# A change to a kernel

A Trainium2 kernel in raw Bass. Each change is traced through the code before it is run; then its result is given, and at the end why.

## The inputs

From the reference program:

~~~python
kernel_name = 'mk_metaformer_d2_conv_nchw128_r4_c515b0'
~~~

The reference program's inputs, by name, type and shape:

~~~text
x: float32 [4, 32, 28, 28]
L0_conv_w_shift1: float32 [32, 32, 1, 1]
L0_conv_w_add1: float32 [32, 32, 1, 1]
L0_conv_bn1_gamma: float32 [32]
L0_conv_bn1_beta: float32 [32]
L0_conv_bn1_mean: float32 [32]
L0_conv_bn1_var: float32 [32]
L0_conv_w_shift2: float32 [32, 32, 3, 3]
L0_conv_w_add2: float32 [32, 32, 3, 3]
L0_conv_bn2_gamma: float32 [32]
L0_conv_bn2_beta: float32 [32]
L0_conv_bn2_mean: float32 [32]
L0_conv_bn2_var: float32 [32]
L0_ffn_ffn_w1: float32 [33, 19, 32, 128]
L0_ffn_ffn_b1: float32 [33, 19, 128]
L0_ffn_ffn_w2: float32 [33, 19, 128, 32]
L0_ffn_ffn_b2: float32 [33, 19, 32]
L0_ffn_wq: float32 [33, 19, 32, 32]
L0_ffn_wk: float32 [33, 19, 32, 32]
L0_ffn_wv: float32 [33, 19, 32, 32]
L0_ffn_wo: float32 [33, 19, 32, 32]
L0_ffn_attn_mask: bool [33, 19]
L0_ffn_ffn_mask: bool [33, 19]
L1_conv_w1: float32 [32, 32, 3, 3]
L1_conv_b1: float32 [32]
L1_conv_w2: float32 [32, 32, 3, 3]
L1_conv_b2: float32 [32]
L1_conv_s_in: float32 [1]
L1_conv_s_a1: float32 [1]
L1_conv_s_a2: float32 [1]
L1_ffn_sigma: float32 [16]
L1_ffn_phi: float32 [1024, 16]
L1_ffn_M_u: float32 [4, 3, 32, 32]
L1_ffn_M_phi_plus: float32 [4, 16, 32, 32]
L1_ffn_M_phi_minus: float32 [4, 16, 32, 32]
L1_ffn_log_weights: float32 [4]
L1_ffn_gumbel: float32 [4]
~~~

## The kernel

This version passes the check below. Parts that the changes do not touch are left out, as marked.

~~~python
from contextlib import ExitStack, contextmanager
import concourse.bass as bass
from concourse import mybir
F32 = mybir.dt.float32
BF16 = mybir.dt.bfloat16
I32 = mybir.dt.int32
U32 = mybir.dt.uint32
U8 = mybir.dt.uint8
ALU = mybir.AluOpType
ACT = mybir.ActivationFunctionType
AX = mybir.AxisListType
ds = bass.ds
P = 128
NIMG, C, SIDE = 4, 32, 28
T = SIDE * SIDE
QU = T // 4
HT = T // 2
HROWS = SIDE // 2
PS_ = SIDE + 2
PADF = 904
NB, NOPS, HID = 33, 19, 128
# ... lines 22 to 24 left out
QT, NQ = 112, 7
NK = 16
NPH = T // 2
LE, LO = NPH + 127, NPH + 128
MAGIC = 12582912.0
SCALE = float(C) ** -0.5
SEGS = [(0, 49, 3), (49, 98, 2), (98, 196, 1), (196, 392, 0)]
PC = dict(g=0, be=2, mu=4, va=6, cb=8, sc=10, lw=13, gu=17, sg=21, n=25)
_c, CC = 0, {}
for _n, _w in (("bones", 128), ("vsel", 32), ("spread", 512), ("eps5", 1), ("eps6", 1), ("head", 0), ("ident", 128), ("nident", 128), ("sel1", 256), ("sel2", 256), ("corr", 128),
               ("perm", 128), ("zero", 128), ("ones", 128), ("dsel", 128), ("dmask", 1),
               ("iota", 4), ("blk4", NB), ("opw", NOPS)):
# ... lines 37 to 72 stand in the diff
    with e.Fori(0, STEPS[0]):
        with e.If(e.snap(code, min_val=0, max_val=4 * NB + 7) > 0):
            with e.Fori(0, STEPS[1]):
                with e.If(e.snap(code, min_val=0, max_val=4 * NB + 7) > 0):
# ... lines 77 to 83 left out
def build(nc, x, par, con, ws1, wa1c, wa1r, ws2, wa2c, wa2r, amt, fmt, fwa, fwb, aw,
          cw1, cw2, phe, pho, mpp, mpm, mu, out):
    with ExitStack() as ctx:
        def sb(name, shape, dt=F32):
            return ctx.enter_context(nc.sbuf_tensor(name, shape, dt))
# ... lines 89 to 111 stand in the diff
        W1R = sb("W1R", [P, HID + 1]); W1B = sb("W1B", [P, 4, HID]); W2S = sb("W2S", [P, C + 1])
# ... lines 113 to 129 stand in the diff
            a = CC[name]
            return CON[0:rows, a:a + (w or P)]
        def par_(name, i=0, w=1):
            return PAR[:, PC[name] + i:PC[name] + i + w]
        def half(ap, h):
            return ap[:, h * HT:(h + 1) * HT]
        def quarter(ap, q):
            return ap[:, q * QU:(q + 1) * QU]
        def rows(ap, h, dh=0, dw=0):
            v = ap[:, 0:PS_ * PS_].rearrange("p (a b) -> p a b", a=PS_)
            return v[:, h * HROWS + dh:h * HROWS + dh + HROWS, dw:dw + SIDE]
        def bank(b, w=HT, rows_=slice(0, P)):
# ... lines 142 to 158 stand in the diff
            "wmx_part wmx_rows wmx_row wmx_bc q_sc q_chain cq_chain cq_done x2_ready q_xin cc_done cv_relu cv_q x3_ready "
            "wexp w_soft w_chain sg_ready d_chain d_ready ar_done ut_done ut_ready urv_ready u_done uev_act uev_dve mix_done y_ready stored"
        ).split()}
        ctx.enter_context(nc.allow_non_contiguous_dma("weights' rows are short"))
        block = ctx.enter_context(nc.Block())
# ... lines 164 to 176 stand in the diff
            sp.dma_start(MPM[:, :, :], mpm).then_inc(s["mst_in"], 16)
            for b in range(NIMG):
                sp.dma_start(MUR[32 * b:32 * b + 32, :, :], mu).then_inc(s["mst_in"], 16)
# ... lines 180 to 185 stand in the diff
            raw = sp.alloc_register("sp_raw")
            sp.load(raw, KINT[0:1, 0:1], bass_reorder=False)
            sp.reg_mov(code, sp.snap(raw) & (OPW - 1))
            chosen = sp.alloc_register("sp_chosen")
            sp.reg_mov(chosen, 1)
            with active_steps(sp, code) as c:
# ... lines 192 to 205 left out
                sp.sem_inc(s["sp_woke"], 1)
# ... lines 207 to 210 left out
            sp.dma_start(out, Y1[:, :]).then_inc(s["stored"], 16)
            sp.wait_ge(s["stored"], 16)
        @block.gpsimd
        def _(g):
            hd = CC["head"]
# ... lines 216 to 227 stand in the diff
                chain += 1
                ins.then_inc(s["d_chain"], 1)
                g.wait_ge(s["d_chain"], chain)
            g.wait_ge(s["mst_in"], 16 * 6)
# ... lines 232 to 251 left out
            g.wait_ge(s["cw_in"], 32)
            cq = 0
            def qlink(ins):
                nonlocal cq
                cq += 1
                ins.then_inc(s["cq_chain"], 1)
                g.wait_ge(s["cq_chain"], cq)
            for i, (src, dst) in enumerate(((CW1, CQ1), (CW2, CQ2))):
                qlink(g.tensor_scalar(src[:, :], src[:, :], QS[:, 2 + i:3 + i], -128.0, ALU.mult, ALU.max))
                qlink(g.tensor_scalar(src[:, :], src[:, :], 127.0, MAGIC, ALU.min, ALU.add))
                g.tensor_scalar(dst[:, :], src[:, :], -MAGIC, None, ALU.add).then_inc(s["cq_done"], 1)
# ... lines 263 to 280 stand in the diff
                for h in range(2):
                    a.wait_ge(s["ln_cent"], 2 * k + h + 1)
                    a.activation(half(SQ, h), half(XC, h), ACT.Square).then_inc(s["ln_sq"], 1)
# ... lines 284 to 330 stand in the diff
            norm(1, "eps5")
            a.wait_ge(s["decided"], 1)
# ... lines 333 to 395 left out
            for i in range(2):
                for h in range(2):
                    a.wait_ge(s["cc_done"], 2 * i + h + 1)
                    a.activation(half(SQ, h), bank(4 + h), ACT.Relu, bias=QS[:, 10 + i:11 + i],
                                 scale=QS[:, 8 + i:9 + i]).then_inc(s["cv_relu"], 1)
            norm(3, "eps5")
            a.wait_ge(s["zeroed"], 6)
            for h in range(2):
                a.wait_ge(s["ln_out"], 6 + h + 1)
                lo = h * HT
                a.activation(URV[:, 1024 - lo - HT:1024 - lo], UPZ[:, 2 + lo + HT - 1:2 + lo - 1:-1],
                             ACT.Copy).then_inc(s["urv_ready"], 1)
            a.wait_ge(s["ut_done"], 1)
            a.activation(UT[:, 0:4, :], PS[:, 4, 0:512].rearrange("p (i m) -> p i m", i=4), ACT.Copy).then_inc(s["ut_ready"], 1)
            for u in range(0, 64, 2):
                a.wait_ge(s["u_done"], u + 1)
                if u >= 8:
                    a.wait_ge(s["mix_done"], u // 4 - 1)
                a.activation(UEV[:, u % 8, :], bank(u % 6), ACT.Copy).then_inc(s["uev_act"], 1)
# ... lines 415 to 420 stand in the diff
                    v.tensor_tensor(half(XC, h), half(src, h), bank(h), ALU.subtract).then_inc(s["ln_cent"], 1)
                v.wait_ge(s["ln_sd"], k + 1)
                v.reciprocal(RSC[:, :], SDC[:, :]).then_inc(s["ln_rs"], 1)
                for h in range(2):
                    v.wait_ge(s["ln_bc"], 2 * k + h + 1)
                    v.tensor_tensor(dst(h), half(XC, h), bank(h), ALU.mult).then_inc(s["ln_out"], 1)
            nw = 0
            def wl(ins):
                nonlocal nw
                nw += 1
# ... lines 431 to 437 stand in the diff
            wl(v.tensor_scalar(WSM[:, 4:8], WSM[:, 0:4], WSM[:, 13:14], None, ALU.subtract))
            v.memset(WSM[:, 16:24], -1.0).then_inc(s["bn_chain"], 1)
            v.wait_ge(s["x_in"], 16)
# ... lines 441 to 478 stand in the diff
                nonlocal nk
                nk += 1
                ins.then_inc(s["key_chain"], 1)
# ... lines 482 to 509 left out
            v.wait_ge(s["cw_in"], 32)
            v.tensor_reduce(WMX[:, 0:1], CW1[:, :], AX.X, ALU.max, apply_absolute_value=True).then_inc(s["wmx_part"], 1)
            v.tensor_reduce(WMX[:, 1:2], CW2[:, :], AX.X, ALU.max, apply_absolute_value=True).then_inc(s["wmx_part"], 1)
            v.wait_ge(s["wexp"], 1)
            v.wait_ge(s["con_in"], 16)
            wl(v.reciprocal(WSM[:, 14:15], WSM[:, 12:13]))
            wl(v.tensor_scalar(WSM[:, 16:20], WSM[:, 8:12], WSM[:, 14:15], None, ALU.mult))
            wl(v.max(MX8[:, :], WSM[:, 16:24]))
            wl(v.max_index(WIX[:, :], MX8[:, :], WSM[:, 16:24]))
            wl(v.tensor_copy(WSM[:, 15:16], WIX[:, 0:1]))
# ... lines 520 to 572 stand in the diff
            norm(1, X1, lambda h: half(H, h))
            def decide(count):
                v.wait_ge(s["row_done"], count)
                row = PS[0:1, 6, 0:NOPS]
# ... lines 577 to 595 left out
            with active_steps(v, code) as c:
# ... lines 597 to 645 left out
                with v.If((c & 2) > 0):
# ... lines 647 to 652 left out
                    for u in range(1, 8, 2):
                        v.wait_ge(s["ffn_h1"], k * 8 + (u + 1))
                        v.tensor_scalar(HIDT[:, u, :], bank(u % 4), B1S, 0.0, ALU.add, ALU.max).then_inc(s["hid_dve"], 1)
                    v.wait_ge(s["ffn_out"], k * 2 + 2)
                    v.tensor_scalar(half(H, 1), bank(5), B2S, None, ALU.add).then_inc(s["ffn_h"], 1)
# ... lines 658 to 663 left out
                v.reg_mov(code, v.snap(code) & (OPW - 1))
            norm(2, X, lambda h: half(XN, h))
# ... lines 666 to 672 stand in the diff
                v.tensor_scalar(rows(XQP, h, 1, 1), grid(half(SD, h)), -MAGIC, None, ALU.add).then_inc(s["q_xin"], 1)
            for h in range(2):
                v.wait_ge(s["cv_relu"], h + 1)
                hold(half(SQ, h), QS[:, 5:6], 0.0, 255.0, half(XC, h))
                v.tensor_scalar(rows(HQP, h, 1, 1), grid(half(XC, h)), -MAGIC, None, ALU.add).then_inc(s["cv_q"], 1)
            for h in range(2):
# ... lines 679 to 681 left out
                v.scalar_tensor_tensor(half(X1, h), half(RS, h), par_("sc", 2), half(X, h), ALU.mult, ALU.add).then_inc(s["x3_ready"], 1)
# ... lines 683 to 698 left out
        def _(t):
            def mm(out_, lhsT, rhs, start=True, stop=True):
                return t.matmul(out_, lhsT, rhs, start=start, stop=stop, skip_group_check=True)
# ... lines 702 to 704 left out
            def spread(h, to):
                for q in (2 * h, 2 * h + 1):
                    last = mm(PS[:, to + h, QU * (q % 2):QU * (q % 2) + QU], con_("spread", 512)[:, P * q:P * q + P], RSC[:, :])
                return last
            def norm(k, src, ready=None):
# ... lines 710 to 716 left out
                for q in range(4):
                    t.wait_ge(s["ln_sq"], 2 * k + q // 2 + 1)
                    last = mm(PS[32 * q:32 * q + 32, 2, 0:QU], con_("vsel", C), quarter(SQ, q))
                last.then_inc(s["ln_var"], 1)
# ... lines 721 to 723 left out
                    spread(h, 0).then_inc(s["ln_bc"], 1)
            t.wait_ge(s["idle_src"], 1)
# ... lines 726 to 781 stand in the diff
                mm(PS[0:1, 6, 0:32], H[:, 0:1], con_("ident", 32)).then_inc(s["row_done"], 1)
                keep_warm(WARM["choice"])
# ... lines 784 to 791 left out
            with active_steps(t, code) as c:
                keep_warm(WARM["weights"])
                with t.If((c & 1) > 0):
# ... lines 795 to 800 left out
                    for j in range(NQ):
                        last = mm(PS[0:QT, 6 + j // 4, P * (j % 4):P * (j % 4) + P], H[:, QT * j:QT * j + QT], W4B[:, 2, :])
                    last.then_inc(s["v_proj"], 1)
                    t.wait_ge(s["keys_done"], k + 1)
                    def scores(b, j):
# ... lines 806 to 812 left out
                        for h in range(2):
                            last = mm(PS[0:QT, pr + h, 0:HT], KEYS[:, QT * j:QT * j + QT], half(QZ[:, b, :], h))
                        last.then_inc(s["st_done"], 1)
                    def maxima_transposed(b):
                        t.wait_ge(s["top_step"], k * 24 + (6 * b + 6))
                        for j in range(NQ):
                            last = mm(PS[0:QT, 2 + j // 4, QT * (j % 4):QT * (j % 4) + QT], TOP[0:QT, QT * j:QT * j + QT],
                                      con_("ident", QT, QT))
                        last.then_inc(s["top_tr"], 1)
                    def maxima_spread(b):
# ... lines 823 to 828 left out
                        for lo in (0, 112, 224, 336, 392, 448, 560, 672):
                            j, h = lo // QT, lo // HT
                            n = min(QT * (j + 1), HT if lo < HT else T) - lo
                            last = mm(PS[0:QT, 4 + h, lo - HT * h:lo - HT * h + n], SMX[0:QT, j:j + 1].to_broadcast([QT, QT]),
                                      con_("nident", QT, QT)[:, lo - QT * j:lo - QT * j + n])
                        last.then_inc(s["mrow_done"], 1)
                    def weigh(b, pair):
# ... lines 836 to 841 left out
                        for h in range(2):
                            for w in range(2):
                                for e in range(2):
                                    j = 2 * pair + e
                                    if j < NQ:
                                        q = 64 * w + 32 * e
                                        last = mm(PS[q:q + 32, 6 + h, 0:HT],
# ... lines 849 to 874 left out
                    for b in range(NIMG):
                        for q in range(4):
                            last = mm(PS[32 * q:32 * q + 32, 4, 0:QU], con_("dsel")[:, 32 * b:32 * b + 32], quarter(AE[b], q),
                                      b == 0, b == 3)
                    last.then_inc(s["att_den"], 1)
                    for h in range(2):
                        for b in range(NIMG):
                            last = mm(PS[32 * b:32 * b + 32, h, 0:HT], W4B[:, 3, 0:C], half(AE[b], h))
# ... lines 883 to 980 left out
    con = np.zeros((P, CC["n"]), np.float32)
# ... lines 982 to 985 left out
    for c8 in range(8):
# ... lines 987 to 990 left out
        cg, b, c8 = r // 32, (r // 8) % 4, r % 8
# ... lines 992 to 1019 left out
    par = np.zeros((P, PC["n"]), np.float32)
# ... lines 1021 to 1029 left out
    ws2 = i["L0_conv_w_shift2"].reshape(C, C, 9).transpose(1, 2, 0)
# ... lines 1031 to 1046 left out
        "wa1c": np.tile(i["L0_conv_w_add1"].reshape(C, C).T, (NIMG, 1)),
        "wa1r": i["L0_conv_w_add1"].reshape(C, C)[co_of_r],
        "ws2": ws2r,
        "wa2c": np.tile(wa2.transpose(1, 2, 0).reshape(C, 9 * C), (NIMG, 1)),
# ... lines 1051 to 1071 left out
~~~

## The check

Each version is built for the chip and then run in the instruction-level simulator with its race detector on. The run must end, and the outputs must be finite and agree with the reference within bounds. A version can fail by a data race, a semaphore race, a deadlock, NaN or inf, wrong values, a read of memory that it has not written, or a refusal by the build. The simulator fills memory that was never written with NaN and refuses most reads of bytes that still belong to an earlier tile.

## Change 1, to the kernel above

~~~diff
--- before.py
+++ after.py
@@ -37,36 +37,14 @@
     CC[_n] = _c
     _c += _w
 CC["n"] = _c
-def on_scalar(c8, cg):
-    return (c8 + 2 * cg) % 8 in (0, 3, 6) or (c8, cg) == (5, 0)
-RG = 3
-DVE_BY = [0]
-ACT_BY = [0]
-for _c8 in range(8):
-    _a = sum(on_scalar(_c8, _g) for _g in range(4))
-    ACT_BY.append(ACT_BY[-1] + _a)
-    DVE_BY.append(DVE_BY[-1] + 4 - _a)
-KINDS = ((0, 1, 1, 0, 0, 0, 2), (0, 1, 1, 2, 1, 0, 0), (1, 0, 1, 0, 0, 2, 1), (2, 0, 0, 1, 1, 1, 0))
-def _row_plan():
-    units = []
-    for cg in range(4):
-        on_act = [c8 for c8 in range(8) if on_scalar(c8, cg)]
-        on_dve = [c8 for c8 in range(8) if not on_scalar(c8, cg)]
-        acts = [(c8, (dw,)) for dw in range(3) for c8 in on_act]
-        pairs = [(c8, (0, 1)) for c8 in on_dve[:3]]
-        ones = [(c8, (2,)) for c8 in on_dve[:3]] + [(c8, (dw,)) for dw in range(3) for c8 in on_dve[3:]]
-        units.append([(acts, ones, pairs)[KINDS[cg][p % 7]].pop(0) for p in range(21)])
-    return [[units[cg][p] for cg in range(4)] for p in range(21)]
-PLAN = _row_plan()
-GROUPS = len(PLAN)
-assert GROUPS % RG == 0
-DVE_ROW = [0]
-ACT_ROW = [0]
-for _units in PLAN:
-    _a = sum(on_scalar(_u[0], _g) for _g, _u in enumerate(_units))
-    ACT_ROW.append(ACT_ROW[-1] + _a)
-    DVE_ROW.append(DVE_ROW[-1] + 4 - _a)
-PAIRS = sum(len(_u[1]) == 2 for _units in PLAN for _u in _units)
+def on_scalar(c8, cg=0):
+    return c8 in (1, 4, 6)
+RG = 5
+CQ = 8
+NG = CQ + 9 * CQ
+ON_ACT = [on_scalar(g % CQ) for g in range(NG)]
+ACT_UPTO = [sum(ON_ACT[:g]) for g in range(NG + 1)]
+DVE_UPTO = [g - a for g, a in enumerate(ACT_UPTO)]
 @contextmanager
 def active_steps(e, code):
     assert STEPS[0] * STEPS[1] * STEPS[2] >= NB
@@ -89,23 +67,30 @@
         def sem(name):
             return ctx.enter_context(nc.semaphore(name))
         PS = ctx.enter_context(nc.psum_tensor("PS", [P, 8, 512], F32))
-        X = sb("X", [P, T]); XN = sb("XN", [P, T]); XC = sb("XC", [P, T]); SQ = sb("SQ", [P, T])
-        SD = sb("SD", [P, T]); RS = sb("RS", [P, T]); SDC = sb("SDC", [P, QU]); RSC = sb("RSC", [P, QU]); Y1 = sb("Y1", [P, T])
-        H1P = sb("H1P", [P, PADF]); Y2P = sb("Y2P", [P, PADF])
+        X = sb("X", [P, T]); XN = sb("XN", [P, T])
+        TMP = sb("TMP", [P, NIMG * PS_ * PS_])
+        XC, SQ, SD, RS = (TMP[:, n * T:n * T + T] for n in range(4))
+        SDC = sb("SDC", [P, QU]); RSC = sb("RSC", [P, QU]); Y1 = sb("Y1", [P, T])
+        H1P = sb("H1P", [P, PADF]); S2P = sb("S2P", [P, PADF])
+        Y2R = TMP[:, :].rearrange("p (b t) -> p b t", b=NIMG)
         X1 = sb("X1", [P, T]); HSUM = sb("H", [P, PS_ * SIDE]); H = HSUM[:, 0:T]
-        arena = sb("arena", [P, 2 * NQ * T])
-        RING = arena[:, 0:4 * RG * T].rearrange("p (n t) -> p n t", n=4 * RG)
+        pool_ = sb("pool_", [P, 2 * NQ * T + NK * (NPH + 1)])
+        RING = pool_[:, 0:RG * NIMG * T].rearrange("p (n b t) -> p n b t", n=RG, b=NIMG)
+        arena = pool_[:, 0:2 * NQ * T]
+        HO = pool_[:, 2 * NQ * T:].rearrange("p (k t) -> p k t", k=NK)
         SCR = arena[:, :].rearrange("p (n t) -> p n t", n=2 * NQ)
         HIDT = arena[:, 0:4 * T].rearrange("p (n t) -> p n t", n=8)
         UEV = arena[:, 0:4 * T].rearrange("p (n t) -> p n t", n=8)
-        HE = sb("HE", [P, NK, NPH]); HO = sb("HO", [P, NK, NPH + 1])
+        HE = sb("HE", [P, NK, NPH])
         QZ = sb("QZ", [P, 4, T])
+        Y1R = QZ
         PAR = sb("PAR", [P, PC["n"]]); CON = sb("CON", [P, CC["n"]])
-        WS1 = sb("WS1", [P, P]); WA1 = sb("WA1", [P, C]); WA1R = sb("WA1R", [P, C])
-        WS2 = sb("WS2", [P, 9, P]); WA2 = sb("WA2", [P, 9 * C]); WA2R = sb("WA2R", [P, 9 * C])
+        WS1 = sb("WS1", [P, P]); DMK = sb("DMK", [P, 1]); CORRN = sb("CORRN", [P, C])
+        WA1 = sb("WA1", [P, CQ]); WA1R = sb("WA1R", [P, C])
+        WS2 = sb("WS2", [P, 9, P]); WA2 = sb("WA2", [P, 9 * CQ]); WA2R = sb("WA2R", [P, 9 * C])
         BN = sb("BN", [P, 24])
         AMT = sb("AMT", [P, NOPS * NB], U8); FMT = sb("FMT", [P, NOPS * NB], U8)
-        AMF = XC[:, 0:NOPS * NB]; KEYT = sb("KEYT", [P, NOPS * NB])
+        AMF = HSUM[:, 0:NOPS * NB]; KEYT = sb("KEYT", [P, NOPS * NB])
         LOOK = sb("LOOK", [P, NOPS * NB]); NEXT = sb("NEXT", [P, NOPS]); CAND = sb("CAND", [P, NOPS]); MX8 = sb("MX8", [P, 8])
         KMAX = sb("KMAX", [P, 1]); PREV = sb("PREV", [P, 1])
         KINT = sb("KINT", [P, 1], I32); PINT = sb("PINT", [P, 1], I32)
@@ -113,17 +98,19 @@
         B1S = W2S[:, C:C + 1]; B2S = W1R[:, HID:HID + 1]
         W4R = sb("W4R", [P, 4, C]); W4B = sb("W4B", [P, 4, P])
         VT = sb("VT", [P, NQ, P]); SMX = sb("SMX", [P, NQ])
+        XS9 = Y1
+        UT = WS2[:, 0:8, :]
         KEYS = Y1; TOP = SD
         AE = [X, XN, XC, SQ]
         CW1 = sb("CW1", [P, 9 * P]); CW2 = sb("CW2", [P, 9 * P])
         CQ1 = sb("CQ1", [P, 9 * P], BF16); CQ2 = sb("CQ2", [P, 9 * P], BF16)
         XQP = H1P[:, 0:PADF // 2].bitcast(BF16); HQP = H1P[:, PADF // 2:PADF].bitcast(BF16)
+        WS1N = CQ2[:, 0:2 * C].bitcast(F32)
+        WS2N = CQ1[:, 0:9 * 2 * C].bitcast(F32).rearrange("p (k m) -> p k m", k=9)
         WMX = sb("WMX", [P, 2]); WRW = sb("WRW", [P, 2]); QS = sb("QS", [P, 24])
         MPP = sb("MPP", [P, 4, P]); MPM = sb("MPM", [P, 4, P]); MSC = sb("MSC", [P, 4, P])
         ASEG = sb("ASEG", [P, 2, 4, P]); MUR = sb("MUR", [P, 4, 96]); MUS = sb("MUS", [P, 4, 96])
         MUB = sb("MUB", [P, 12, P]); WSM = sb("WSM", [P, 48]); WIX = sb("WIX", [P, 8], U32)
-        UT = WS2[:, 0:8, :]
-        XS9 = RS
         UPZ = CW1[:, 0:2 + 1024]
         URV = CW2[:, 0:1024]
         def con_(name, w=None, rows=P):
@@ -142,17 +129,23 @@
             return PS[rows_, b, 0:w]
         def score_banks(b, j):
             return 0 if b and j == 0 else 2 * ((j + 1) % 2)
-        def window(dh, dw):
-            return Y2P[:, ds(dh * PS_ + dw, SIDE * PS_)].rearrange("p (a b) -> p a b", b=PS_)[:, :, 0:SIDE]
+        def window(tap):
+            v = Y2R.rearrange("p b (r c) -> p b r c", r=PS_)
+            return v[:, :, tap // 3:tap // 3 + SIDE, tap % 3:tap % 3 + SIDE]
+        def inner(b0, h, n=2):
+            v = Y2R.rearrange("p b (r c) -> p b r c", r=PS_)
+            return v[:, b0:b0 + n, 1 + h * HROWS:1 + h * HROWS + HROWS, 1:1 + SIDE]
         def grid(ap):
             return ap.rearrange("p (a b) -> p a b", b=SIDE)
-        SEL = {True: con_("sel1", 256).rearrange("p (c m) -> p c m", c=8),
-               False: con_("sel2", 256).rearrange("p (c m) -> p c m", c=8)}
+        SEL = {True: con_("sel1", 256).rearrange("p (c m) -> p c m", c=CQ),
+               False: con_("sel2", 256).rearrange("p (c m) -> p c m", c=CQ)}
+        def by_image(src, n, c0=0, w=None):
+            return [(slice(32 * b, 32 * b + 32), bass.AP(src.tensor, c0 + 8 * n * b, [[32 * n, 4], [n, 8], [1, w or n]])) for b in range(NIMG)]
         s = {n: sem(n) for n in (
-            "sp_woke idle_src x_low_in x_in par_in con_in wa1_in w_a_in sum_in mask_in ws2_in cw_in strip_in mst_in "
+            "sp_woke idle_src corr_in ws_rep x_low_in x_in par_in con_in wa1_in w_a_in sum_in mask_in ws2_in cw_in strip_in mst_in "
             "ln_mean ln_cent ln_sq ln_var ln_sd ln_rs ln_bc ln_out con_head "
-            "bn_sd bn_ready bn_chain pads zeroed c1_done y1_ready ring_free dve_unit pair_part act_unit adder_done "
-            "h1_ready c2_done y2_ready xs9_ready xs9_chain h2_ready perm_done x1_tmp x1_ready "
+            "bn_sd bn_ready bn_chain pads zeroed c1_done y1_ready ring_free dve_unit act_unit adder_done "
+            "h1_ready c2_done y2_ready s2_done s2_ready xs9_ready xs9_chain h2_ready x1_tmp x1_ready "
             "key_chain key_ready row_done decided "
             "ffn_wa ffn_wb att_w ffn_diag ffn_h1 hid_act hid_dve ffn_out ffn_h att_diag wo_diag att_proj keys_done qz_act qz_dve v_proj v_done "
             "st_done score_cp top_step top_tr smax_done mrow_done less_max exp_done pv_done ae_done att_den att_rs att_bc att_wo att_num att_h "
@@ -164,13 +157,23 @@
         @block.sync
         def _(sp):
             sp.dma_start(half(X, 0), half(x, 0)).then_inc(s["x_in"], 16)
-            sp.dma_start(PAR[:, :], par).then_inc(s["par_in"], 16)
-            sp.dma_start(WS1[:, :], ws1).then_inc(s["wa1_in"], 16)
-            sp.dma_start(WA1[:, :], wa1c).then_inc(s["wa1_in"], 16)
-            sp.dma_start(WA1R[:, :], wa1r).then_inc(s["sum_in"], 16)
-            sp.dma_start(WA2R[:, :], wa2r).then_inc(s["sum_in"], 16)
-            sp.dma_start(WS2[:, :, :], ws2).then_inc(s["ws2_in"], 16)
-            sp.dma_start(WA2[:, :], wa2c).then_inc(s["w_a_in"], 16)
+            for q, rows_ in by_image(par, PC["n"], 0, PC["cb"]):
+                sp.dma_start(PAR[q, 0:PC["cb"]], rows_).then_inc(s["par_in"], 16)
+            sp.dma_start(PAR[:, PC["cb"]:], par[:, PC["cb"]:]).then_inc(s["par_in"], 16)
+            sp.dma_start(WS1N, bass.AP(ws1.tensor, 0, [[C * P + C, NIMG], [P, C], [1, C]])).then_inc(s["wa1_in"], 16)
+            sp.dma_start(WA1[:, :], bass.AP(wa1c.tensor, 0, [[CQ, 4], [C, C], [1, CQ]])).then_inc(s["wa1_in"], 16)
+            for q, rows_ in by_image(con, CC["n"], CC["dmask"], 1):
+                sp.dma_start(DMK[q, :], rows_).then_inc(s["sum_in"], 16)
+            for q, rows_ in by_image(wa1r, C):
+                sp.dma_start(WA1R[q, :], rows_).then_inc(s["sum_in"], 16)
+            for q, rows_ in by_image(wa2r, 9 * C):
+                sp.dma_start(WA2R[q, :], rows_).then_inc(s["sum_in"], 16)
+            for b in range(NIMG):
+                for g in range(4):
+                    sp.dma_start(WS2N[32 * b + 8 * g:32 * b + 8 * g + 8, :, :],
+                                 bass.AP(ws2.tensor, (32 * g + 8 * b) * 9 * P + C * b, [[9 * P, 8], [P, 9], [1, C]])).then_inc(s["ws2_in"], 16)
+            for q in range(4):
+                sp.dma_start(WA2[32 * q:32 * q + 32, :], bass.AP(wa2c.tensor, CQ * q, [[9 * C, C], [C, 9], [1, CQ]])).then_inc(s["w_a_in"], 16)
             sp.dma_start(AMT[0:1, :], amt).then_inc(s["mask_in"], 16)
             sp.dma_start(FMT[0:1, :], fmt).then_inc(s["mask_in"], 16)
             sp.dma_start(MPP[:, :, :], mpp).then_inc(s["mst_in"], 16)
@@ -180,6 +183,7 @@
             sp.dma_start(CW1[:, :], cw1).then_inc(s["cw_in"], 16)
             sp.dma_start(CW2[:, :], cw2).then_inc(s["cw_in"], 16)
             sp.dma_start(HE[:, :, :], bass.AP(phe.tensor, 0, [[1, P], [LE, NK], [1, NPH]])).then_inc(s["strip_in"], 16)
+            sp.wait_ge(s["adder_done"], 2)
             sp.dma_start(HO[:, :, :], bass.AP(pho.tensor, 0, [[1, P], [LO, NK], [1, NPH + 1]])).then_inc(s["strip_in"], 16)
             sp.wait_ge(s["decided"], 1)
             code = sp.alloc_register("sp_code"); which = sp.alloc_register("sp_which")
@@ -216,12 +220,29 @@
             g.dma_start(CON[:, 0:hd], con[:, 0:hd]).then_inc(s["con_head"], 16)
             g.dma_start(CON[:, hd:], con[:, hd:]).then_inc(s["con_in"], 16)
             g.memset(H1P[:, :], 0.0).then_inc(s["pads"], 1)
-            g.memset(Y2P[:, :], 0.0).then_inc(s["pads"], 1)
+            g.memset(S2P[:, :], 0.0).then_inc(s["pads"], 1)
+            g.wait_ge(s["wa1_in"], 32)
+            g.tensor_copy(WS1[:, :].rearrange("p (n m) -> p n m", n=4),
+                          WS1N.unsqueeze(1).to_broadcast([P, 4, C])).then_inc(s["ws_rep"], 1)
+            g.wait_ge(s["con_in"], 16)
+            g.tensor_copy(CORRN[0:C, :].rearrange("p (a c) -> p a c", a=4),
+                          con_("corr").rearrange("p (a b c) -> p a b c", a=4, b=NIMG)[0:C, :, 0, :]).then_inc(s["corr_in"], 1)
+            g.wait_ge(s["ws2_in"], 256)
+            for tap in range(9):
+                g.tensor_copy(WS2[:, tap, :].rearrange("p (n m) -> p n m", n=4),
+                              WS2N[:, tap, :].unsqueeze(1).to_broadcast([P, 4, C])).then_inc(s["ws_rep"], 1)
             g.memset(W1B[:, :, :], 0.0).then_inc(s["zeroed"], 1)
             g.memset(W4B[:, :, :], 0.0).then_inc(s["zeroed"], 1)
             g.memset(MUB[:, :, :], 0.0).then_inc(s["zeroed"], 1)
+            g.wait_ge(s["ln_out"], 2)
+            edge = Y2R.rearrange("p b (r c) -> p b r c", r=PS_)
+            for e in (edge[:, :, 0, :], edge[:, :, PS_ - 1, :], edge[:, :, 1:1 + SIDE, 0], edge[:, :, 1:1 + SIDE, PS_ - 1]):
+                g.memset(e, 0.0).then_inc(s["pads"], 1)
+            g.wait_ge(s["adder_done"], 1)
             g.memset(QZ[:, :, :], 0.0).then_inc(s["zeroed"], 1)
             g.wait_ge(s["zeroed"], 4)
+            g.wait_ge(s["adder_done"], 2)
+            g.memset(H1P[:, :], 0.0).then_inc(s["pads"], 1)
             chain = 0
             def link(ins):
                 nonlocal chain
@@ -263,18 +284,6 @@
             g.wait_ge(s["cq_done"], 2)
             g.memset(UPZ, 0.0).then_inc(s["zeroed"], 1)
             g.memset(URV, 0.0).then_inc(s["zeroed"], 1)
-            g.wait_ge(s["y2_ready"], 2)
-            g.memset(H1P[:, :], 0.0).then_inc(s["pads"], 1)
-            y2 = Y2P[:, 0:PS_ * PS_].rearrange("p (a b) -> p a b", a=PS_)
-            hs = HSUM[:, :].rearrange("p (a b) -> p a b", a=PS_)
-            g.tensor_tensor(hs, y2[:, :, 0:SIDE], y2[:, :, 1:1 + SIDE], ALU.add).then_inc(s["xs9_chain"], 1)
-            g.wait_ge(s["xs9_chain"], 1)
-            g.tensor_tensor(hs, hs, y2[:, :, 2:2 + SIDE], ALU.add).then_inc(s["xs9_chain"], 1)
-            g.wait_ge(s["xs9_chain"], 2)
-            xs = grid(XS9[:, :])
-            g.tensor_tensor(xs, hs[:, 0:SIDE, :], hs[:, 1:1 + SIDE, :], ALU.add).then_inc(s["xs9_chain"], 1)
-            g.wait_ge(s["xs9_chain"], 3)
-            g.tensor_tensor(xs, xs, hs[:, 2:2 + SIDE, :], ALU.add).then_inc(s["xs9_ready"], 1)
         @block.scalar
         def _(a):
             def norm(k, eps):
@@ -284,47 +293,50 @@
                 a.wait_ge(s["ln_var"], k + 1)
                 a.activation(SDC[:, :], bank(2, QU), ACT.Sqrt, bias=con_(eps, 1)).then_inc(s["ln_sd"], 1)
             a.dma_start(half(X, 1), half(x, 1)).then_inc(s["x_low_in"], 16)
-            a.wait_ge(s["par_in"], 16)
+            a.wait_ge(s["par_in"], 80)
             a.wait_ge(s["con_head"], 16)
             a.activation(BN[:, 0:2], par_("va", 0, 2), ACT.Sqrt, bias=con_("eps5", 1)).then_inc(s["bn_sd"], 1)
             a.activation(WSM[:, 36:40], par_("sg", 0, 4), ACT.Sqrt).then_inc(s["sg_ready"], 1)
             a.wait_ge(s["sg_ready"], 1)
             a.activation(WSM[:, 40:44], WSM[:, 36:40], ACT.Sqrt).then_inc(s["sg_ready"], 1)
             norm(0, "eps6")
-            a.wait_ge(s["c1_done"], 1)
-            a.activation(half(Y1, 0), bank(4), ACT.Copy).then_inc(s["y1_ready"], 1)
-            a.wait_ge(s["y1_ready"], 2)
+            for h in range(2):
+                a.wait_ge(s["c1_done"], h + 1)
+                a.activation(Y1R[:, 0:2, h * HT:h * HT + HT], PS[:, 4 - 4 * h:6 - 4 * h, 0:HT], ACT.Copy).then_inc(s["y1_ready"], 1)
+            a.wait_ge(s["y1_ready"], 4)
             a.wait_ge(s["wa1_in"], 32)
-            for g in range(8):
-                slot = g % RG
-                if g >= RG:
-                    a.wait_ge(s["ring_free"], g - RG + 1)
-                for cg in range(4):
-                    if on_scalar(g, cg):
-                        co = 8 * cg + g
-                        a.activation(RING[:, 4 * slot + cg, :], Y1[:, :], ACT.Abs, bias=WA1[:, co:co + 1],
-                                     scale=-1.0).then_inc(s["act_unit"], 1)
+            for g in range(CQ):
+                if ON_ACT[g]:
+                    if g >= RG:
+                        a.wait_ge(s["ring_free"], g - RG + 1)
+                    a.activation(RING[:, g % RG, :, :], Y1R[:, :, :], ACT.Abs, bias=WA1[:, g:g + 1],
+                                 scale=-1.0).then_inc(s["act_unit"], 1)
             a.wait_ge(s["adder_done"], 1)
             a.wait_ge(s["bn_ready"], 1)
-            a.wait_ge(s["pads"], 2)
+            a.wait_ge(s["pads"], 1)
             for h in range(2):
                 a.activation(rows(H1P, h, 1, 1), grid(bank(6 + h)), ACT.Relu, bias=BN[:, 10:11],
                              scale=BN[:, 8:9]).then_inc(s["h1_ready"], 1)
             a.wait_ge(s["w_chain"], 2)
             a.activation(WSM[:, 8:12], WSM[:, 4:8], ACT.Exp, accum_out=WSM[:, 12:13]).then_inc(s["wexp"], 1)
             a.activation(WSM[:, 44:45], con_("eps6", 1), ACT.Sqrt)
-            a.wait_ge(s["c2_done"], 1)
-            a.activation(rows(Y2P, 0, 1, 1), grid(bank(4)), ACT.Copy).then_inc(s["y2_ready"], 1)
-            a.wait_ge(s["y2_ready"], 2)
-            a.wait_ge(s["w_a_in"], 16)
-            with a.Fori(0, 3) as dh:
-                for p, units in enumerate(PLAN):
-                    a.wait_ge(s["ring_free"], dh * GROUPS + (8 + p - RG + 1))
-                    for cg, (c8, dws) in enumerate(units):
-                        if on_scalar(c8, cg):
-                            a.activation(grid(RING[:, 4 * ((8 + p) % RG) + cg, :]), window(dh, dws[0]), ACT.Abs,
-                                         bias=WA2[:, ds(dh * 96 + (32 * dws[0] + 8 * cg + c8), 1)],
-                                         scale=-1.0).then_inc(s["act_unit"], 1)
+            a.wait_ge(s["pads"], 6)
+            for h in range(2):
+                a.wait_ge(s["c2_done"], h + 1)
+                a.activation(inner(0, h), PS[:, 4 * h:4 * h + 2, 0:HT].rearrange("p b (r c) -> p b r c", r=HROWS),
+                             ACT.Copy).then_inc(s["y2_ready"], 1)
+            a.wait_ge(s["y2_ready"], 4)
+            a.wait_ge(s["w_a_in"], 64)
+            for n in range(9 * CQ):
+                g = CQ + n
+                if n == CQ:
+                    for h in range(2):
+                        a.wait_ge(s["s2_done"], h + 1)
+                        a.activation(rows(S2P, h, 1, 1), grid(bank(4 + h)), ACT.Copy).then_inc(s["s2_ready"], 1)
+                if ON_ACT[g]:
+                    a.wait_ge(s["ring_free"], g - RG + 1)
+                    a.activation(RING[:, g % RG, :, :].rearrange("p b (r c) -> p b r c", r=SIDE), window(n // CQ), ACT.Abs,
+                                 bias=WA2[:, n:n + 1], scale=-1.0).then_inc(s["act_unit"], 1)
             a.wait_ge(s["adder_done"], 2)
             for h in range(2):
                 a.activation(half(SQ, h), bank(6 + h), ACT.Relu, bias=BN[:, 11:12], scale=BN[:, 9:10]).then_inc(s["h2_ready"], 1)
@@ -415,6 +427,24 @@
         @block.vector
         def _(v):
             nln = 0
+            nb = 2
+            def bl(ins):
+                nonlocal nb
+                nb += 1
+                ins.then_inc(s["bn_chain"], 1)
+                v.wait_ge(s["bn_chain"], nb)
+            def batch_norms():
+                v.wait_ge(s["sum_in"], 16 * 12)
+                v.tensor_reduce(BN[:, 2:3], WA1R[:, :], AX.X, ALU.add)
+                bl(v.tensor_reduce(BN[:, 3:4], WA2R[:, :], AX.X, ALU.add))
+                v.wait_ge(s["bn_sd"], 1)
+                bl(v.reciprocal(BN[:, 4:6], BN[:, 0:2]))
+                bl(v.tensor_tensor(BN[:, 6:8], BN[:, 4:6], par_("g", 0, 2), ALU.mult))
+                v.tensor_scalar(BN[:, 8:10], BN[:, 6:8], -1.0, None, ALU.mult)
+                v.wait_ge(s["con_in"], 16)
+                bl(v.scalar_tensor_tensor(BN[:, 12:14], BN[:, 2:4], DMK[:, 0:1], par_("mu", 0, 2), ALU.mult, ALU.subtract))
+                bl(v.tensor_tensor(BN[:, 14:16], BN[:, 12:14], BN[:, 6:8], ALU.mult))
+                v.tensor_tensor(BN[:, 10:12], BN[:, 14:16], par_("be", 0, 2), ALU.add).then_inc(s["bn_ready"], 1)
             def norm(k, src, dst, dst_free=None):
                 for h in range(2):
                     v.wait_ge(s["ln_mean"], 2 * k + h + 1)
@@ -431,7 +461,7 @@
                 ins.then_inc(s["w_chain"], 1)
                 v.wait_ge(s["w_chain"], nw)
             v.memset(XC[:, 0:QU], 0.0).then_inc(s["idle_src"], 1)
-            v.wait_ge(s["par_in"], 16)
+            v.wait_ge(s["par_in"], 80)
             wl(v.tensor_tensor(WSM[:, 0:4], par_("lw", 0, 4), par_("gu", 0, 4), ALU.add))
             v.tensor_reduce(WSM[:, 13:14], WSM[:, 0:4], AX.X, ALU.max).then_inc(s["bn_chain"], 1)
             v.wait_ge(s["bn_chain"], 1)
@@ -441,38 +471,19 @@
             v.wait_ge(s["x_low_in"], 16)
             norm(0, X, lambda h: half(XN, h))
             v.wait_ge(s["bn_chain"], 2)
-            nb = 2
-            def bl(ins):
-                nonlocal nb
-                nb += 1
-                ins.then_inc(s["bn_chain"], 1)
-                v.wait_ge(s["bn_chain"], nb)
-            def batch_norms():
-                v.wait_ge(s["sum_in"], 32)
-                v.tensor_reduce(BN[:, 2:3], WA1R[:, :], AX.X, ALU.add)
-                bl(v.tensor_reduce(BN[:, 3:4], WA2R[:, :], AX.X, ALU.add))
-                v.wait_ge(s["bn_sd"], 1)
-                bl(v.reciprocal(BN[:, 4:6], BN[:, 0:2]))
-                bl(v.tensor_tensor(BN[:, 6:8], BN[:, 4:6], par_("g", 0, 2), ALU.mult))
-                v.tensor_scalar(BN[:, 8:10], BN[:, 6:8], -1.0, None, ALU.mult)
-                bl(v.scalar_tensor_tensor(BN[:, 12:14], BN[:, 2:4], con_("dmask", 1), par_("mu", 0, 2), ALU.mult, ALU.subtract))
-                bl(v.tensor_tensor(BN[:, 14:16], BN[:, 12:14], BN[:, 6:8], ALU.mult))
-                v.tensor_tensor(BN[:, 10:12], BN[:, 14:16], par_("be", 0, 2), ALU.add).then_inc(s["bn_ready"], 1)
-            v.wait_ge(s["c1_done"], 2)
-            v.tensor_copy(half(Y1, 1), bank(5)).then_inc(s["y1_ready"], 1)
-            v.wait_ge(s["y1_ready"], 2)
+            for h in range(2):
+                v.wait_ge(s["c1_done"], h + 1)
+                v.tensor_copy(Y1R[:, 2:4, h * HT:h * HT + HT], PS[:, 6 - 4 * h:8 - 4 * h, 0:HT]).then_inc(s["y1_ready"], 1)
+            v.wait_ge(s["y1_ready"], 4)
             v.wait_ge(s["wa1_in"], 32)
-            for g in range(8):
-                slot = g % RG
-                if g == 4:
+            for g in range(CQ):
+                if g == 5:
                     batch_norms()
-                if g >= RG:
-                    v.wait_ge(s["ring_free"], g - RG + 1)
-                for cg in range(4):
-                    if not on_scalar(g, cg):
-                        co = 8 * cg + g
-                        v.tensor_scalar(RING[:, 4 * slot + cg, :], Y1[:, :], WA1[:, co:co + 1], None,
-                                        ALU.max).then_inc(s["dve_unit"], 1)
+                if not ON_ACT[g]:
+                    if g >= RG:
+                        v.wait_ge(s["ring_free"], g - RG + 1)
+                    v.tensor_scalar(RING[:, g % RG, :, :], Y1R[:, :, :], WA1[:, g:g + 1], None,
+                                    ALU.max).then_inc(s["dve_unit"], 1)
             v.wait_ge(s["mask_in"], 32)
             nk = 0
             def kl(ins):
@@ -520,53 +531,70 @@
             wl(v.tensor_scalar(WSM[:, 28:32], con_("iota", 4), WSM[:, 15:16], None, ALU.is_equal))
             wl(v.tensor_tensor(WSM[:, 32:36], WSM[:, 28:32], WSM[:, 16:20], ALU.subtract))
             v.tensor_tensor(WSM[:, 24:28], WSM[:, 32:36], WSM[:, 16:20], ALU.add).then_inc(s["w_soft"], 1)
-            v.wait_ge(s["wmx_rows"], 1)
-            v.tensor_reduce(WRW[0:1, :], PS[0:1, 0, 0:256].rearrange("p (a b) -> p a b", a=2), AX.X, ALU.max).then_inc(s["wmx_row"], 1)
-            v.wait_ge(s["wmx_bc"], 1)
+            v.wait_ge(s["pads"], 6)
+            for h in range(2):
+                v.wait_ge(s["c2_done"], h + 1)
+                v.tensor_copy(inner(2, h), PS[:, 4 * h + 2:4 * h + 4, 0:HT].rearrange("p b (r c) -> p b r c", r=HROWS)).then_inc(s["y2_ready"], 1)
             nq = 0
             def ql(ins):
                 nonlocal nq
                 nq += 1
                 ins.then_inc(s["q_chain"], 1)
                 v.wait_ge(s["q_chain"], nq)
-            ql(v.tensor_scalar(QS[:, 0:2], PS[:, 1, 0:2], 1.0 / 127.0, None, ALU.mult))
-            v.reciprocal(QS[:, 2:4], QS[:, 0:2]).then_inc(s["q_sc"], 1)
-            ql(v.reciprocal(QS[:, 4:7], par_("sc", 0, 3)))
-            ql(v.tensor_tensor(QS[:, 8:10], QS[:, 0:2], par_("sc", 0, 2), ALU.mult))
-            ql(v.reciprocal(QS[:, 12:14], QS[:, 8:10]))
-            ql(v.tensor_tensor(QS[:, 14:16], par_("cb", 0, 2), QS[:, 12:14], ALU.mult))
-            ql(v.tensor_scalar(QS[:, 14:16], QS[:, 14:16], -2.0 ** 31, 2.0 ** 31, ALU.max, ALU.min))
-            ql(v.tensor_scalar(QS[:, 16:18], QS[:, 14:16], MAGIC, -MAGIC, ALU.add, ALU.add))
-            ql(v.tensor_tensor(QS[:, 18:20], QS[:, 14:16], QS[:, 14:16], ALU.mult))
-            ql(v.tensor_scalar(QS[:, 18:20], QS[:, 18:20], 2.0 ** 44, None, ALU.is_lt))
-            ql(v.tensor_tensor(QS[:, 16:18], QS[:, 16:18], QS[:, 14:16], ALU.subtract))
-            ql(v.tensor_tensor(QS[:, 16:18], QS[:, 16:18], QS[:, 18:20], ALU.mult))
-            ql(v.tensor_tensor(QS[:, 16:18], QS[:, 16:18], QS[:, 14:16], ALU.add))
-            ql(v.tensor_tensor(QS[:, 10:12], QS[:, 16:18], QS[:, 8:10], ALU.mult))
-            v.wait_ge(s["c2_done"], 2)
-            v.tensor_copy(rows(Y2P, 1, 1, 1), grid(bank(5))).then_inc(s["y2_ready"], 1)
-            v.wait_ge(s["y2_ready"], 2)
-            v.wait_ge(s["w_a_in"], 16)
-            with v.Fori(0, 3) as dh:
-                done = 0
-                for p, units in enumerate(PLAN):
-                    v.wait_ge(s["ring_free"], dh * GROUPS + (8 + p - RG + 1))
-                    mine = [(cg, u) for cg, u in enumerate(units) if not on_scalar(u[0], cg)]
-                    for cg, (c8, dws) in sorted(mine, key=lambda m: -len(m[1][1])):
-                        ins = v.tensor_scalar(grid(RING[:, 4 * ((8 + p) % RG) + cg, :]), window(dh, dws[0]),
-                                              WA2[:, ds(dh * 96 + (32 * dws[0] + 8 * cg + c8), 1)], None, ALU.max)
-                        ins.then_inc(s["dve_unit" if len(dws) == 1 else "pair_part"], 1)
-                    for cg, (c8, dws) in mine:
-                        if len(dws) == 2:
-                            done += 1
-                            v.wait_ge(s["pair_part"], dh * PAIRS + done)
-                            unit = grid(RING[:, 4 * ((8 + p) % RG) + cg, :])
-                            v.scalar_tensor_tensor(unit, window(dh, dws[1]),
-                                                   WA2[:, ds(dh * 96 + (32 * dws[1] + 8 * cg + c8), 1)], unit,
-                                                   ALU.max, ALU.add).then_inc(s["dve_unit"], 1)
-            for h in range(2):
-                v.wait_ge(s["perm_done"], h + 1)
-                v.tensor_tensor(half(XC, h), bank(4 + h), half(XN, h), ALU.add).then_inc(s["x1_tmp"], 1)
+            def widest():
+                v.wait_ge(s["wmx_rows"], 1)
+                v.tensor_reduce(WRW[0:1, :], PS[0:1, 0, 0:256].rearrange("p (a b) -> p a b", a=2), AX.X, ALU.max).then_inc(s["wmx_row"], 1)
+            def scales():
+                v.wait_ge(s["wmx_bc"], 1)
+                ql(v.tensor_scalar(QS[:, 0:2], PS[:, 1, 0:2], 1.0 / 127.0, None, ALU.mult))
+                v.reciprocal(QS[:, 2:4], QS[:, 0:2]).then_inc(s["q_sc"], 1)
+                ql(v.reciprocal(QS[:, 4:7], par_("sc", 0, 3)))
+                ql(v.tensor_tensor(QS[:, 8:10], QS[:, 0:2], par_("sc", 0, 2), ALU.mult))
+                ql(v.reciprocal(QS[:, 12:14], QS[:, 8:10]))
+                ql(v.tensor_tensor(QS[:, 14:16], par_("cb", 0, 2), QS[:, 12:14], ALU.mult))
+            y2 = S2P[:, 0:PS_ * PS_].rearrange("p (a b) -> p a b", a=PS_)
+            hs = HSUM[:, :].rearrange("p (a b) -> p a b", a=PS_)
+            xs = grid(XS9[:, :])
+            def box(step):
+                if step == 0:
+                    v.wait_ge(s["s2_ready"], 2)
+                    v.tensor_tensor(hs, y2[:, :, 0:SIDE], y2[:, :, 1:1 + SIDE], ALU.add).then_inc(s["xs9_chain"], 1)
+                else:
+                    v.wait_ge(s["xs9_chain"], step)
+                if step == 1:
+                    v.tensor_tensor(hs, hs, y2[:, :, 2:2 + SIDE], ALU.add).then_inc(s["xs9_chain"], 1)
+                if step == 2:
+                    v.tensor_tensor(xs, hs[:, 0:SIDE, :], hs[:, 1:1 + SIDE, :], ALU.add).then_inc(s["xs9_chain"], 1)
+                if step == 3:
+                    v.tensor_tensor(xs, xs, hs[:, 2:2 + SIDE, :], ALU.add).then_inc(s["xs9_ready"], 1)
+            def biases():
+                ql(v.tensor_scalar(QS[:, 14:16], QS[:, 14:16], -2.0 ** 31, 2.0 ** 31, ALU.max, ALU.min))
+                ql(v.tensor_scalar(QS[:, 16:18], QS[:, 14:16], MAGIC, -MAGIC, ALU.add, ALU.add))
+                ql(v.tensor_tensor(QS[:, 18:20], QS[:, 14:16], QS[:, 14:16], ALU.mult))
+                ql(v.tensor_scalar(QS[:, 18:20], QS[:, 18:20], 2.0 ** 44, None, ALU.is_lt))
+                ql(v.tensor_tensor(QS[:, 16:18], QS[:, 16:18], QS[:, 14:16], ALU.subtract))
+                ql(v.tensor_tensor(QS[:, 16:18], QS[:, 16:18], QS[:, 18:20], ALU.mult))
+                ql(v.tensor_tensor(QS[:, 16:18], QS[:, 16:18], QS[:, 14:16], ALU.add))
+                ql(v.tensor_tensor(QS[:, 10:12], QS[:, 16:18], QS[:, 8:10], ALU.mult))
+            v.wait_ge(s["y2_ready"], 4)
+            v.wait_ge(s["w_a_in"], 64)
+            for n in range(9 * CQ):
+                g = CQ + n
+                if n == 20:
+                    widest()
+                if n == 32:
+                    scales()
+                if n == 44:
+                    biases()
+                if n in (14, 26, 38, 50):
+                    box((n - 14) // 12)
+                if not ON_ACT[g]:
+                    v.wait_ge(s["ring_free"], g - RG + 1)
+                    v.tensor_scalar(RING[:, g % RG, :, :].rearrange("p b (r c) -> p b r c", r=SIDE), window(n // CQ),
+                                    WA2[:, n:n + 1], None, ALU.max).then_inc(s["dve_unit"], 1)
+            for h in range(2):
+                v.wait_ge(s["h2_ready"], h + 1)
+                v.tensor_tensor(half(XC, h), half(SQ, h), half(XN, h), ALU.add).then_inc(s["x1_tmp"], 1)
                 v.wait_ge(s["x1_tmp"], h + 1)
                 v.scalar_tensor_tensor(half(X1, h), half(XC, h), 0.0, half(X, h), ALU.max, ALU.add).then_inc(s["x1_ready"], 1)
             v.wait_ge(s["x1_ready"], 2)
@@ -666,7 +694,7 @@
             def hold(src, recip, low, high, tmp):
                 ql(v.tensor_scalar(tmp, src, recip, low, ALU.mult, ALU.max))
                 ql(v.tensor_scalar(tmp, tmp, high, MAGIC, ALU.min, ALU.add))
-            v.wait_ge(s["pads"], 3)
+            v.wait_ge(s["pads"], 7)
             for h in range(2):
                 v.wait_ge(s["ln_out"], 4 + h + 1)
                 hold(half(XN, h), QS[:, 4:5], -128.0, 127.0, half(SD, h))
@@ -726,56 +754,59 @@
             keep_warm(WARM["inputs"], XC)
             t.wait_ge(s["con_head"], 16)
             norm(0, X)
-            t.wait_ge(s["wa1_in"], 32)
+            t.wait_ge(s["ws_rep"], 1)
             for h in range(2):
                 t.wait_ge(s["ln_out"], h + 1)
-                mm(bank(4 + h), WS1[:, :], half(XN, h)).then_inc(s["c1_done"], 1)
-            def group(c8s, slot):
+                for b in range(NIMG):
+                    q = slice(32 * b, 32 * b + 32)
+                    last = mm(bank(4 - 4 * h + b), WS1[q, :], half(XN, h)[q, :])
+                last.then_inc(s["c1_done"], 1)
+            def group(g):
+                t.wait_ge(s["dve_unit"], DVE_UPTO[g + 1])
+                t.wait_ge(s["act_unit"], ACT_UPTO[g + 1])
                 for h in range(2):
-                    for cg in range(4):
-                        last = mm(PS[32 * cg:32 * cg + 32, 6 + h, 0:HT], SEL[on_scalar(c8s[cg], cg)][:, c8s[cg], :],
-                                  half(RING[:, 4 * slot + cg, :], h), start=False, stop=False)
-                return last
+                    for b in range(NIMG):
+                        last = mm(PS[32 * b:32 * b + 32, 6 + h, 0:HT], SEL[ON_ACT[g]][:, g % CQ, :], half(RING[:, g % RG, b, :], h), False, False)
+                last.then_inc(s["ring_free"], 1)
             t.wait_ge(s["con_in"], 16)
-            t.wait_ge(s["y1_ready"], 2)
-            for h in range(2):
-                mm(bank(6 + h), con_("corr"), half(Y1, h))
-            for g in range(8):
-                t.wait_ge(s["dve_unit"], DVE_BY[g + 1])
-                t.wait_ge(s["act_unit"], ACT_BY[g + 1])
-                last = group([g] * 4, g % RG)
-                last.then_inc(s["ring_free"], 1)
+            t.wait_ge(s["y1_ready"], 4)
+            t.wait_ge(s["corr_in"], 1)
+            for h in range(2):
+                for b in range(NIMG):
+                    mm(PS[32 * b:32 * b + 32, 6 + h, 0:HT], CORRN[0:C, :], half(Y1R[0:C, b, :], h), True, False)
+            for g in range(CQ):
+                group(g)
             mm(PS[0:1, 5, 500:501], CON[:, 0:1], CON[:, 0:1]).then_inc(s["adder_done"], 1)
-            t.wait_ge(s["ws2_in"], 16)
+            t.wait_ge(s["ws_rep"], 10)
             for h in range(2):
                 for tap in range(9):
                     if h == 0 and tap in (0, 6):
                         t.wait_ge(s["h1_ready"], tap // 6 + 1)
-                    if h and tap == 2:
-                        t.wait_ge(s["wmx_part"], 2)
-                        for i in range(2):
-                            last = mm(PS[0:1, 0, 128 * i:128 * i + 128], WMX[:, i:i + 1], con_("ident"))
-                        last.then_inc(s["wmx_rows"], 1)
-                    if h and tap == 5:
-                        t.wait_ge(s["wmx_row"], 1)
-                        mm(PS[:, 1, 0:2], con_("ones", P, 1), WRW[0:1, :]).then_inc(s["wmx_bc"], 1)
-                    last = mm(grid(bank(4 + h)), WS2[:, tap, :], rows(H1P, h, tap // 3, tap % 3), tap == 0, tap == 8)
+                    for b in range(NIMG):
+                        q = slice(32 * b, 32 * b + 32)
+                        last = mm(grid(bank(4 * h + b)), WS2[q, tap, :], rows(H1P, h, tap // 3, tap % 3)[q], tap == 0, tap == 8)
                 last.then_inc(s["c2_done"], 1)
-            t.wait_ge(s["y2_ready"], 2)
-            for h in range(2):
-                mm(grid(bank(6 + h)), con_("zero"), rows(Y2P, h, 1, 1))
-            with t.Fori(0, 3) as dh:
-                for p, units in enumerate(PLAN):
-                    t.wait_ge(s["dve_unit"], dh * DVE_ROW[GROUPS] + (DVE_BY[8] + DVE_ROW[p + 1]))
-                    t.wait_ge(s["act_unit"], dh * ACT_ROW[GROUPS] + (ACT_BY[8] + ACT_ROW[p + 1]))
-                    group([c8 for c8, _ in units], (8 + p) % RG).then_inc(s["ring_free"], 1)
+            t.wait_ge(s["y2_ready"], 4)
+            for h in range(2):
+                for b in range(NIMG):
+                    last = mm(grid(PS[32 * b:32 * b + 32, 4 + h, 0:HT]), CORRN[0:C, :], inner(b, h, 1)[0:C, 0, :, :])
+                last.then_inc(s["s2_done"], 1)
+            for h in range(2):
+                mm(bank(6 + h), con_("zero"), half(XN, h), True, False)
+            for n in range(9 * CQ):
+                if n == 8:
+                    t.wait_ge(s["wmx_part"], 2)
+                    for i in range(2):
+                        last = mm(PS[0:1, 0, 128 * i:128 * i + 128], WMX[:, i:i + 1], con_("ident"))
+                    last.then_inc(s["wmx_rows"], 1)
+                if n == 26:
+                    t.wait_ge(s["wmx_row"], 1)
+                    mm(PS[:, 1, 0:2], con_("ones", P, 1), WRW[0:1, :]).then_inc(s["wmx_bc"], 1)
+                group(CQ + n)
             t.wait_ge(s["xs9_ready"], 1)
             for h in range(2):
-                last = mm(bank(6 + h), con_("corr"), half(XS9, h), start=False, stop=False)
+                last = mm(bank(6 + h), con_("ident"), half(XS9, h), False, False)
             last.then_inc(s["adder_done"], 1)
-            for h in range(2):
-                t.wait_ge(s["h2_ready"], h + 1)
-                mm(bank(4 + h), con_("perm"), half(SQ, h)).then_inc(s["perm_done"], 1)
             norm(1, X1, "x1_ready")
             t.wait_ge(s["ln_out"], 4)
             def token_row():
~~~

### Trace

1. Hunks in order.
- Plan tables become `on_scalar(c8)` in (1,4,6), RG=5, CQ=8, NG=80, `ACT_UPTO`, `DVE_UPTO`.
- Buffers: XC, SQ, SD, RS become slices of TMP, shared with Y2R. S2P replaces Y2P. RING and HO share `pool_`. Y1R=QZ, AMF moves to HSUM, XS9=Y1. WS1N and WS2N lie in CQ2 and CQ1. DMK and CORRN are new; WA1 and WA2 shrink.
- `window`, `inner`, `by_image`, the semaphore list (corr_in, ws_rep, s2_done, s2_ready).
- SP: loads split; HO waits `adder_done` 2.
- Pool: replication copies, edge memsets, later QZ and H1P memsets; box sum removed.
- ACT, DVE, PE: image-per-bank convolutions, 8+72 groups, box sum on DVE, permutation removed.

2. Space. In floats per partition: X, XN 1568; TMP 3600; SDC, RSC 392; Y1 784; H1P, S2P 1808; X1 784; HSUM 840; `pool_` 10976+6288=17264; HE 6272; QZ 3136; PAR 25; CON 2139. WS1 through WA2R add 1713, BN 24, masks about 314, KEYT and LOOK 1254, FFN and attention weights 2217, CW 2304, CQ 1152, the MPP to MUB family 4864, small tiles about 150. The total is about 52,600 floats, or 210,400 bytes. The Trainium skill gives about 208 KiB usable, 212,992 bytes. Growth over the old layout is 464+33-24-216=257 floats, 1028 bytes. About 2.5 KB remains; rounding about 60 tensors to 32 bytes costs under 1.9 KB. It fits, narrowly.

3. Do the channel layouts agree? WA1 uses `[[CQ, 4], [C, C], [1, CQ]]`: partition 32g+ci, column c8 gets source offset 8g+32ci+c8, the weight of output 8g+c8. SEL sends partition group g to column 8g+c8, so the output at partitions 32b is in natural channel order. PAR columns below cb=8 must follow: `by_image` reads row 32g+8b+c8 into 32b+8g+c8, the inverse of `r // 32, (r // 8) % 4, r % 8`. WA1R, WA2R and DMK use the same map. That removes the need for `perm`.

4. WS1N reads block (b,b) at b*(C*P+C). WS2N for b,g reads rows 32g+8b and columns C*b of each tap into 32b+8g, matching H1P's natural order. Pool replicates 32 columns four times, so bank b holds image b in every partition group. WA2 column n is tap*8+c8, used with `window(n // CQ)` and `g % CQ`; last n=71 gives tap 8, c8=7. CORRN takes corr rows 0..31, image 0, giving column 8a+c.

5. Load counts. par: 4+1 DMAs, 80. wa1_in: 2, 32. sum_in: 12, and `16 * 12`. ws2_in: 16, 256. w_a_in: 4, 64. All waits ask for the full total, which the Trainium skill requires of DMA completion. Some sources are 3-D while the destinations are 2-D (4x8xw into 32 rows, 4x32x32 into 128); element counts and row order match. Whether the builder accepts the unequal ranks is not settled by any printed line.

6. First convolution banks. h=0 writes 4..7, h=1 writes 0..3 after `ln_out` 2. Norm 0 reads banks 0, 1 and 2; `ln_out` 2 follows the last DVE read, and the ACT read precedes it through `ln_sd`. ACT takes 4:6 then 0:2, DVE 6:8 then 2:4. Correction writes to 6 and 7 wait `y1_ready` 4, the total of both engines. Each image's row tile has its own bank, so row tiles do not meet in one bank.

7. Ring. First trips g=0..4 need no wait. g=5 on DVE waits `ring_free` 1, slot 0. Middle g=40: slot 0, waits 36, while the slot's last user was group 35, the 36th increment. Last g=79: slot 4, waits 75. PE waits `DVE_UPTO[80]`=50 and `ACT_UPTO[80]`=30. ON_ACT repeats every eight, 3 and 5, so the totals agree. PE completes matmuls in program order, so the increment on the last one of a group covers the rest.

8. Second convolution. c2 h=0 writes 0..3, evacuated earlier. h=1 writes 4..7; banks 6 and 7 are read by ACT's H1P pass, and PE waits `h1_ready` 2 at tap 6 of h=0. The lower half's row 15 is needed first by taps 6..8, also covered. s2 writes 4 and 5 after `y2_ready` 4, to which ACT and DVE add two each.

9. Could Y2R overwrite live TMP data? Edge memsets wait `ln_out` 2; XC's last norm read is then finished and SQ's PE read precedes `ln_var`. AMF left XC for HSUM. Interior copies wait `pads` 6: H1P, S2P and four edges. `pads` 1 for ACT covers H1P, the first Pool memset. After the sums, ACT writes SQ only after `adder_done` 2, which follows every unit counted by PE, so all window reads are over. DVE writes XC after `h2_ready`.

10. Box sum. Does S2P arrive? ACT copies it at n=8 after `s2_done`; DVE step 0 at n=14 waits `s2_ready` 2. Steps run at 14, 26, 38, 50 with chain values 1, 2, 3. It writes HSUM over AMF; DVE's own mask work comes earlier, and its waits would stand in the key lines, which are left out. XS9=Y1 has no earlier user now. Correcting before the box sum is linear and padding stays zero, hence `ident` is right in the final matmul.

11. Deadlock through the scales? PE at n=8 needs `wmx_part`, posted before the DVE loop. DVE at n=20 waits `wmx_rows`, posted at PE n=8. PE at n=26 needs `wmx_row` from DVE n=20, and DVE at n=32 needs `wmx_bc` from PE n=26. Each edge points backward. Banks 0 and 1 are free after `y2_ready` 4.

12. Pool now waits `adder_done` 1 and 2 before the mixing chain. What precedes those needs from Pool only `ws_rep` 10, `corr_in` and `pads` 6, all issued earlier. DVE posts `q_sc` without waiting for Pool's quantisation. `zeroed` 4 arrives only after `adder_done` 1, and its printed waiter comes later. SP's HO load waits `adder_done` 2 with all convolution loads already issued; HO's bytes overlap RING slots 3 and 4, and that wait closes it.

13. QZ's memset waits `adder_done` 1, after correction reads and all eight units of Y1R. CQ1 and CQ2 are rewritten on Pool after chained waits that follow the replication copies, each core keeping its own partitions. H1P's second clear follows convolution two through `adder_done` 2, and DVE waits `pads` 7. `bl` still starts at 2, with its `bn_chain` wait of 2 kept before.

14. Operand legality: windows and inner views have partition plus three free dimensions; Pool touches no PSUM; PSUM outputs have 392 columns. The DVE reads PSUM across two banks in one access, which the Trainium skill allows on this chip.

15. No fault was traced. The riskiest new access is Y2R over XC and SQ, closed by `g.wait_ge(s["ln_out"], 2)` and later `a.wait_ge(s["adder_done"], 2)`. Remaining doubt lies in unequal DMA ranks, the narrow space and left-out users of moved buffers. The forecast is that the version passes.

Verdict before the run: it passes the check (chance of passing: 77 in 100).

### Result

The version passed the check. It also gave the right result on a Trainium2 chip.

## Why change 1 passed

A near version failed with a data race:

~~~text
RaceCondition: Single-core race (core 0)
READ(QZ) without proper synchronization with prior op WRITE(QZ) which is Pool instruction #27, but this READ is only synchronized with Pool instructions through #26.
Prior Instruction I-250 :  PL Memset wait:S[adder_done]>=1 out=[dt.float32@QZ_set:[[3136, 128], [1, 3136]]] mode=Const constant=0  update:S[zeroed]++1
Current Instruction I-1955 :  PE Matmult out=[dt.float32@PS_set+3072:[[4096, 128], [1, 392]]] in=[dt.float32@QZ_set:[[3136, 128], [1, 392]], dt.float32@CON_set+1698:[[2139, 128], [1, 128]]] start_tensor_calc=True stop_tensor_calc=False tile_size=(128, 128) tile_position=(0, 0) 
~~~

From that version to this one:

~~~diff
--- before.py
+++ after.py
@@ -793,5 +793,5 @@
                 last.then_inc(s["s2_done"], 1)
             for h in range(2):
-                mm(bank(6 + h), con_("zero"), half(Y1R[:, 0, :], h), True, False)
+                mm(bank(6 + h), con_("zero"), half(XN, h), True, False)
             for n in range(9 * CQ):
                 if n == 8:
~~~

The easy break is the PE matmul that opens banks 6 and 7 for the second set of groups. It multiplies `con_("zero")` by some finite tile, and this version takes `half(XN, h)`. Both halves of XN were written by DVE in norm 0, and PE already waited `ln_out` up to 2 during the first convolution. In the printed lines XN is next written by `norm(2, X, ...)`, after work that needs PE's later matmuls.

The near version differs only there: it read `half(Y1R[:, 0, :], h)`, and Y1R is QZ. Pool runs `g.memset(QZ[:, :, :], 0.0)` after `adder_done` 1, which PE itself posts before the second convolution. PE's later waits on Pool, such as `ws_rep` 10, concern earlier Pool instructions. The message says so: the read is synchronised only through #26 and the memset is #27. Its output at PS+3072 is bank 6 (6 × 512), with 392 elements of QZ as input.

The rule comes from the message: a read needs proper synchronization with the prior write, here a wait by PE that covers Pool's memset. The memset's own wait protects only the earlier Y1R readers: the correction matmuls and the eight units. No chip run of the near version is shown.

The trace in hindsight. The forecast was right, but the trace never examined the zero matmul, the place where the near version broke. Step 13 came closest: it ordered QZ's memset after its early readers, yet did not look for readers after it. Steps 7, 9 and 11 soundly close the ring, Y2R and the scale chain.

Step 14 is false in "PSUM outputs have 392 columns": the moved matmuls write 128 and 2 columns, and the `adder_done` one writes 1; all fit a bank. Step 12's "only" leaves out `con_head` and `con_in`, whose DMAs Pool also issues; they stand before its waits too, so the conclusion holds.

The pass settles the open doubts of steps 2 and 5: the build accepted the space and the unequal DMA ranks. Step 10 leaned on left-out key lines for HSUM. The chip run agreed with the simulator.

To carry over. When a buffer is reused and another engine clears it behind a semaphore, check the readers that come after that clear as well as those before it, even a dummy operand multiplied by zero.
